# A change to a kernel

A Trainium2 kernel in raw Bass. Each change is traced through the code before it is run; then its result is given, and at the end why.

## The inputs

From the reference program:

~~~python
kernel_name = 'mk_decoder_preln_d2_seqx_r8_af3dd3'
~~~

The reference program's inputs, by name, type and shape:

~~~text
x: float32 [4, 512, 128]
ctx_1024: float32 [4, 77, 128]
fside_BxSxS2_0: float32 [4, 512, 77]
L0_attn_w_in: float32 [384, 128]
L0_attn_b_in: float32 [384]
L0_attn_w_out: float32 [128, 128]
L0_attn_b_out: float32 [128]
L0_xattn_Wq: float32 [128, 128]
L0_xattn_bq: float32 [128]
L0_xattn_Wk: float32 [128, 128]
L0_xattn_bk: float32 [128]
L0_xattn_Wv: float32 [128, 128]
L0_xattn_bv: float32 [128]
L0_xattn_beta_risk: float32 []
L0_xattn_beta_prio: float32 []
L0_xattn_beta_impl: float32 []
L0_ffn_gate_w: float32 [16, 128]
L0_ffn_w_gate: float32 [16, 128, 64]
L0_ffn_w_up: float32 [16, 128, 64]
L0_ffn_w_down: float32 [16, 64, 128]
L0_ffn_ws_gate: float32 [128, 64]
L0_ffn_ws_up: float32 [128, 64]
L0_ffn_ws_down: float32 [64, 128]
L1_attn_q_w: float32 [128, 128]
L1_attn_q_b: float32 [128]
L1_attn_k_w: float32 [128, 128]
L1_attn_k_b: float32 [128]
L1_attn_v_w: float32 [128, 128]
L1_attn_v_b: float32 [128]
L1_attn_conv_w: float32 [128, 1, 3]
L1_attn_conv_b: float32 [128]
L1_attn_out_w: float32 [128, 128]
L1_attn_out_b: float32 [128]
L1_xattn_gamma_media: float32 [128]
L1_xattn_beta_media: float32 [128]
L1_xattn_gamma_lat: float32 [128]
L1_xattn_beta_lat: float32 [128]
L1_xattn_Wq: float32 [128, 1024]
L1_xattn_bq: float32 [1024]
L1_xattn_Wkv: float32 [128, 2048]
L1_xattn_bkv: float32 [2048]
L1_xattn_Wo: float32 [1024, 128]
L1_xattn_bo: float32 [128]
L1_ffn_gate_weight: float32 [32, 128]
L1_ffn_e_score_correction_bias: float32 [32]
L1_ffn_experts_gate_up: float32 [32, 128, 128]
L1_ffn_experts_down: float32 [32, 128, 64]
L1_ffn_shared_gate_w: float32 [128, 128]
L1_ffn_shared_up_w: float32 [128, 128]
L1_ffn_shared_down_w: float32 [128, 128]
~~~

## The kernel

This version passes the check below. Parts that the changes do not touch are left out, as marked.

~~~python
from contextlib import ExitStack
import numpy as np
import concourse.bass as bass
from concourse import mybir
F32 = mybir.dt.float32
F32R = mybir.dt.float32r
BF16 = mybir.dt.bfloat16
ACT = mybir.ActivationFunctionType
ALU = mybir.AluOpType
AX_X = mybir.AxisListType.X
P = 128
B = 4
# ... lines 13 to 24 left out
BF16_ONE = 0x3F80
PARTS = 3
TERMS_Q = [0, 0, 0, 1, 1, 2]
TERMS_K = [0, 1, 2, 0, 1, 0]
KROWS = 96
SLOT_E = 33
ROUTE_ROWS = PARTS * SLOT_E
COLS = {}
_n = 0
for _name, _w in [("a_qkv", 3 * D), ("a_out", D), ("b_q", D), ("b_k", D), ("b_v", D), ("c_gate", 16),
                  ("c_gu", 9 * 2 * D), ("c_down", 9 * D), ("d_q", D), ("d_k", D), ("d_v", D), ("d_out", D),
                  ("e_q", XH * D), ("e_k", XH * D), ("e_vT", XH * D), ("e_o", XH * D), ("f_gate", 32),
                  ("f_gu", 17 * 2 * D), ("f_down", 17 * D)]:
    COLS[_name] = (_n, _n + _w)
    _n += _w
W_COLS = _n
COL = {}
for _name, _w in [("a_bq", 1), ("a_bk", 1), ("a_bv", 1), ("b_bq", 1), ("b_bk", 1), ("d_bq", 1), ("d_bk", 1),
                  ("conv_w", 3), ("conv_b", 1), ("g_lat", 1), ("b_lat", 1), ("g_med", 1), ("b_med", 1),
                  ("e_bo", 1), ("e_bq", XH), ("e_bk", XH), ("e_bv", XH)]:
    COL[_name] = (sum(w for _, w in COL.values()), _w)
N_COL = sum(w for _, w in COL.values())
ROW = {}
for _name, _w in [("a_bo", D), ("b_bv", D), ("d_bv", D), ("d_bo", D), ("g_lat", D), ("b_lat", D),
                  ("g_med", D), ("b_med", D), ("e_score", 32), ("betas", 3)]:
    ROW[_name] = (sum(w for _, w in ROW.values()), _w)
N_ROW = sum(w for _, w in ROW.values())
class Memory:
    def __init__(self, nc, ctx, prefix):
        self.nc, self.ctx, self.prefix = nc, ctx, prefix
    def sb(self, name, shape, dt=F32):
        return self.ctx.enter_context(self.nc.sbuf_tensor(self.prefix + name, shape, dt))
    def sem(self, name):
        return self.ctx.enter_context(self.nc.semaphore(self.prefix + name))
STAGE_SEMS = 55
SEM_SETS = [range(256 - 2 * STAGE_SEMS, 256 - STAGE_SEMS), range(256 - STAGE_SEMS, 256)]
class Stage(Memory):
    def __init__(self, nc, ctx, prefix, k):
        super().__init__(nc, ctx, prefix)
        self.ids = iter(SEM_SETS[k.stage % 2])
        self.last_set = SEM_SETS[(k.stage + 1) % 2] if k.stage else None
        k.stage += 1
    def sem(self, name):
        return self.ctx.enter_context(self.nc.semaphore(self.prefix + name, next(self.ids)))
    def clear_last(self, pool):
        if self.last_set:
            pool.sem_clear(self.last_set)
class Kept:
    pass
def wait_apart(eng, k, sem, value):
    eng.wait_ge(sem, value)
    eng.sem_inc(k.passed, 1)
def col(k, name, i=0, rows=P):
    at = COL[name][0] + i
    return k.cols[0:rows, at:at + 1]
def row(k, name, rows=P):
    at, w = ROW[name]
    return k.rows[0:rows, at:at + w]
def weight(k, name):
    a, b = COLS[name]
    return k.w[:, a:b]
class Norm:
    def __init__(self, m, name, batches=B, tiles=QT, rows=P):
        self.tiles, self.rows = tiles, rows
        n = batches * tiles
        self.stats = m.sb(name + "_stats", [P, n, 6])
        self.mv = m.sb(name + "_mean_var", [P, n, 2])
        self.var_eps = m.sb(name + "_var_eps", [P, n])
        self.rstd = m.sb(name + "_rstd", [P, n])
        self.minus_mean = m.sb(name + "_minus_mean", [P, n])
        self.shift = m.sb(name + "_shift", [P, n])
        self.out = m.sb(name + "_normed", [P, n, D])
        self.stats_done = m.sem(name + "_stats_done")
        self.aggregated = m.sem(name + "_aggregated")
        self.var_ready = m.sem(name + "_var_ready")
        self.rstd_ready = m.sem(name + "_rstd_ready")
        self.shift_ready = m.sem(name + "_shift_ready")
        self.ready = m.sem(name + "_ready")
        self.scalar_ready = m.sem(name + "_scalar_ready")
    def wait_ready(self, eng, b):
# ... lines 105 to 121 stand in the diff
def norm_rstd(pool, k, n, b):
    r, at = n.rows, slice(b * n.tiles, (b + 1) * n.tiles)
    pool.wait_ge(n.var_ready, b + 1)
    pool.tensor_tensor(n.rstd[0:r, at], n.var_eps[0:r, at], k.minus_half[0:r, 0:n.tiles],
                       ALU.pow).then_inc(n.rstd_ready, 1)
    if n.tiles > 1:
        pool.wait_ge(n.rstd_ready, b + 1)
        pool.tensor_tensor(n.shift[0:r, at], n.minus_mean[0:r, at], n.rstd[0:r, at],
                           ALU.mult).then_inc(n.shift_ready, 1)
def scalar_tiles(n):
    return n.tiles - n.tiles // 2
def norm_scalar(act, n, x):
    for b in range(B):
        act.wait_ge(n.shift_ready, b + 1)
        for t in range(b * n.tiles + scalar_tiles(n), (b + 1) * n.tiles):
            last = act.activation(n.out[:, t, :], x[:, t, :], ACT.Identity, bias=n.shift[:, t:t + 1],
                                  scale=n.rstd[:, t:t + 1])
        last.then_inc(n.scalar_ready, 1)
def norm_apply(dve, n, x, b):
    r = n.rows
    dve.wait_ge(n.rstd_ready, b + 1)
    for t in range(b * n.tiles, b * n.tiles + scalar_tiles(n)):
# ... lines 144 to 154 stand in the diff
    for q in range(QT):
        last = pe.transpose(k.ps[:, bank, q * P:(q + 1) * P], src[:, b * QT + q, :], k.ident[:, :])
    return last
RING = 4
PARTS_RING = 6
class Split:
    def __init__(self, m):
        self.full = m.sb("split_full", [P, RING, S])
        self.rest = m.sb("split_rest", [P, RING, S])
        self.parts = m.sb("split_parts", [P, PARTS_RING, PARTS, S], BF16)
        self.full_ready = m.sem("split_full_ready")
        self.high_ready = m.sem("split_high_ready")
        self.rest_ready = m.sem("split_rest_ready")
        self.mid_ready = m.sem("split_mid_ready")
        self.low_ready = m.sem("split_low_ready")
def split_scalar(act, s, widths, stored):
    for i in range(2 * B + 1):
        if i < 2 * B:
            w = widths[i % 2]
            act.wait_ge(s.full_ready, i + 1)
            if i >= PARTS_RING:
                act.wait_ge(stored[(i - PARTS_RING) // 2], 32)
            act.copy(s.parts[:, i % PARTS_RING, 0, 0:w], s.full[:, i % RING, 0:w]).then_inc(s.high_ready, 1)
        if i >= 1:
            j, w = i - 1, widths[(i - 1) % 2]
            act.wait_ge(s.rest_ready, j + 1)
            act.copy(s.parts[:, j % PARTS_RING, 1, 0:w], s.rest[:, j % RING, 0:w]).then_inc(s.mid_ready, 1)
def split_vector(dve, s, widths, make_full):
    for i in range(2 * B + 3):
        if i < 2 * B:
            if i >= RING:
                dve.wait_ge(s.rest_ready, i - RING + 1)
            make_full(i, s.full[:, i % RING, 0:widths[i % 2]]).then_inc(s.full_ready, 1)
        if 1 <= i <= 2 * B:
            j, w = i - 1, widths[(i - 1) % 2]
            dve.wait_ge(s.high_ready, j + 1)
            if j >= RING:
                dve.wait_ge(s.low_ready, j - RING + 1)
            dve.tensor_tensor(s.rest[:, j % RING, 0:w], s.full[:, j % RING, 0:w], s.parts[:, j % PARTS_RING, 0, 0:w],
                              ALU.subtract).then_inc(s.rest_ready, 1)
        if i >= 3:
            j, w = i - 3, widths[(i - 3) % 2]
            dve.wait_ge(s.mid_ready, j + 1)
            dve.tensor_tensor(s.parts[:, j % PARTS_RING, 2, 0:w], s.rest[:, j % RING, 0:w], s.parts[:, j % PARTS_RING, 1, 0:w],
                              ALU.subtract).then_inc(s.low_ready, 1)
def store_parts(sp, k, s, b, widths, stored):
    for i in (0, 1):
        sp.wait_ge(s.low_ready, 2 * b + i + 1)
        w = widths[i]
        sp.dma_start(k.scratch[i, b, :, :, 0:w].rearrange("c p t -> p c t"),
                     s.parts[:, (2 * b + i) % PARTS_RING, :, 0:w]).then_inc(stored[b], 16)
def load_stacks(sp, k, b, widths, stored, signal):
    sp.wait_ge(stored[b], 32)
    for term in range(len(TERMS_Q)):
        at = slice(HD * term, HD * (term + 1))
        for i, (stack, parts) in enumerate(((k.q_stack, TERMS_Q), (k.k_stack, TERMS_K))):
            w = widths[i]
            sp.dma_start(stack[at, b % 2, :, 0:w],
                         k.scratch[i, b, parts[term], :, 0:w].rearrange("(h d) t -> d h t", d=HD)
                         ).then_inc(signal, 16)
STACK_LOADED = 16 * 2 * len(TERMS_Q)
def load_weights(sp, k, name, lo, hi):
    sp.dma_start(k.w[:, lo:hi], k.w_dram[:, lo:hi]).then_inc(k.w_loaded[name], 16)
def attn0_project(nc, k):
    with ExitStack() as ctx:
        m = Stage(nc, ctx, "a_", k)
        n = Norm(m, "norm")
        s = Split(m)
        xT = n.out[:, :, :].rearrange("p (b q) d -> p b (q d)", b=B)
        in_psum, xT_ready = m.sem("x_in_psum"), m.sem("xT_ready")
        q_done, k_done, v_done = m.sem("q_done"), m.sem("k_done"), m.sem("v_done")
        ctx_done, ctx_copied, zeroed = m.sem("ctx_done"), m.sem("ctx_copied"), m.sem("zeroed")
        block = ctx.enter_context(nc.Block())
        scale = float(HD) ** -0.5
        wa = weight(k, "a_qkv")
        @block.sync
        def _(sp):
            x_dram = k.x_dram.rearrange("b (q p) d -> p (b q) d", p=P)
            for b in range(B):
                sp.dma_start(k.x[:, b * QT:(b + 1) * QT, :], x_dram[:, b * QT:(b + 1) * QT, :]
                             ).then_inc(k.x_loaded[b], 16)
            sp.dma_start(k.ident[:, :], k.ident_dram).then_inc(k.small_loaded, 16)
            sp.dma_start(k.cols[:, :], k.cols_dram).then_inc(k.small_loaded, 16)
            sp.dma_start(k.rows[:, :], k.rows_dram.partition_broadcast(P)).then_inc(k.small_loaded, 16)
            sp.dma_start(k.ctxT[:, :], k.ctxT_dram).then_inc(k.small_loaded, 16)
            load_weights(sp, k, "ab", 0, COLS["c_gate"][0])
            for b in range(B):
                store_parts(sp, k, s, b, (S, S), k.a_stored)
                if b == 0:
                    sp.wait_ge(zeroed, 2)
                    load_stacks(sp, k, 0, (S, S), k.a_stored, k.a_loaded[0])
        @block.gpsimd
        def _(pool):
            m.clear_last(pool)
            pool.memset(k.minus_half[:, :], -0.5).then_inc(k.constants_set, 1)
            pool.wait_ge(k.constants_set, 1)
            for b in range(B):
                norm_rstd(pool, k, n, b)
            for b in range(2):
                pool.memset(k.q_stack[0:KROWS, b, :, :].bitcast(F32), 0.0).then_inc(zeroed, 1)
                pool.memset(k.k_stack[0:KROWS, b, :, :].bitcast(F32), 0.0).then_inc(zeroed, 1)
        @block.vector
        def _(dve):
            for i in range(B + 1):
                if i < B:
                    dve.wait_ge(k.x_loaded[i], 16)
                    norm_statistics(dve, n, k.x, i)
                if i >= 1:
                    norm_apply(dve, n, k.x, i - 1)
            dve.wait_ge(ctx_done, 2)
            dve.tensor_tensor(k.ctx_v[0:C, :, :], k.ps[0:C, 7, :].rearrange("c (b d) -> c b d", b=B),
                              row(k, "b_bv", C).unsqueeze(1).broadcast_to([C, B, D]),
                              ALU.add).then_inc(ctx_copied, 1)
            def full(i, out):
                b = i // 2
                if i % 2 == 0:
                    dve.wait_ge(q_done, b + 1)
                    return dve.tensor_scalar(out, k.ps[:, 4 + b, :], col(k, "a_bq"), scale,
                                             ALU.add, ALU.mult)
                dve.wait_ge(k_done, b + 1)
                return dve.tensor_scalar(out, k.ps[:, b, :], col(k, "a_bk"), None, ALU.add)
            split_vector(dve, s, (S, S), full)
        @block.tensor
        def _(pe):
            pe.wait_ge(k.small_loaded, 64)
            pe.wait_ge(k.w_loaded["ab"], 16)
            pe.matmul(k.ps[:, 6, 0:B * C], weight(k, "b_k"), k.ctxT[:, :], start=True,
                      stop=True).then_inc(ctx_done, 1)
            for b in range(B):
                last = pe.matmul(k.ps[0:C, 7, b * D:(b + 1) * D], k.ctxT[:, b * C:(b + 1) * C],
                                 weight(k, "b_v"), start=True, stop=True)
            last.then_inc(ctx_done, 1)
            for i in range(B + 1):
                if i < B:
                    n.wait_ready(pe, i)
                    transpose_batch(pe, k, n.out, i, i).then_inc(in_psum, 1)
                if i == 0:
                    continue
                b = i - 1
                if b == 2:
                    pe.wait_ge(ctx_copied, 2)
                pe.wait_ge(xT_ready, b + 1)
                pe.matmul(k.ps[:, 4 + b, :], wa[:, 0:D], xT[:, b, :], start=True, stop=True).then_inc(q_done, 1)
                pe.matmul(k.ps[:, b, :], wa[:, D:2 * D], xT[:, b, :], start=True, stop=True).then_inc(k_done, 1)
            for b in range(B):
                pe.wait_ge(s.full_ready, 2 * b + 1)
                pe.matmul(k.ps[:, 4 + b, :], wa[:, 2 * D:3 * D], xT[:, b, :], start=True,
                          stop=True).then_inc(v_done, 1)
        @block.scalar
        def _(act):
            norm_scalar(act, n, k.x)
            act.wait_ge(ctx_done, 1)
            act.activation(k.ctx_kT[:, :], k.ps[:, 6, 0:B * C], ACT.Identity,
                           bias=col(k, "b_bk")).then_inc(ctx_copied, 1)
            for b in range(B):
                act.wait_ge(in_psum, b + 1)
                act.copy(xT[:, b, :], k.ps[:, b, :]).then_inc(xT_ready, 1)
            split_scalar(act, s, (S, S), k.a_stored)
            for b in range(B):
                act.wait_ge(v_done, b + 1)
                act.activation(k.vT[:, b, :], k.ps[:, 4 + b, :], ACT.Identity,
                               bias=col(k, "a_bv")).then_inc(k.v_ready, 1)
def attn0_heads(nc, k):
    with ExitStack() as ctx:
        m = Stage(nc, ctx, "ah_", k)
        minus_max = m.sb("minus_max", [P, B * H, QT])
        scored, max_ready, slots_free = m.sem("scored"), m.sem("max_ready"), m.sem("slots_free")
        stack_used = m.sem("stack_used")
        block = ctx.enter_context(nc.Block())
        PAIRS = H // 2
        @block.gpsimd
        def _(pool):
            m.clear_last(pool)
        @block.sync
        def _(sp):
            load_stacks(sp, k, 1, (S, S), k.a_stored, k.a_loaded[1])
            sp.dma_start(k.side[:, :, :], k.side_dram.rearrange("b (q p) c -> p (b q) c", p=P)
                         ).then_inc(k.side_loaded, 16)
            sp.dma_start(k.sel[:, :, :], k.sel_dram).then_inc(k.side_loaded, 16)
            sp.dma_start(k.ident16[:, :], k.ident16_dram).then_inc(k.side_loaded, 16)
            sp.dma_start(k.media[0:C, :, :], k.ctx_dram.rearrange("b c d -> c b d")
                         ).then_inc(k.media_loaded, 16)
            load_weights(sp, k, "cd", COLS["c_gate"][0], COLS["e_q"][0])
            load_weights(sp, k, "e", COLS["e_q"][0], COLS["f_gate"][0])
            load_weights(sp, k, "f", COLS["f_gate"][0], W_COLS)
            for b in range(2, B):
                sp.wait_ge(stack_used, b - 1)
                load_stacks(sp, k, b, (S, S), k.a_stored, k.a_loaded[b])
        @block.tensor
        def _(pe):
            for b in range(B):
                pe.wait_ge(k.a_loaded[b], STACK_LOADED)
# ... lines 347 to 459 left out
        last = pe.matmul(k.ps[:, bank, q * r.experts:(q + 1) * r.experts], xT[:, b, q * P:(q + 1) * P],
                         gate, start=True, stop=True)
# ... lines 462 to 470 left out
        last = pe.transpose(out[0:ROUTE_ROWS, q * P:(q + 1) * P],
                            r.parts[:, b * QT + q, :, :].rearrange("p c e -> p (c e)"), k.ident16[:, :])
    last.then_inc(r.turned, 1)
def attn0_out_xattn0(nc, k):
    with ExitStack() as ctx:
# ... lines 476 to 499 left out
        def _(pool):
            m.clear_last(pool)
            for b in range(B):
                at = slice(b * QT, (b + 1) * QT)
# ... lines 504 to 511 left out
        def _(dve):
            at = ROW["betas"][0]
            dve.tensor_tensor(beta[:, 0:1], k.rows[:, at:at + 1], k.rows[:, at + 1:at + 2],
# ... lines 515 to 517 left out
            dve.tensor_tensor(beta[:, 1:2], beta[:, 0:1], k.rows[:, at + 2:at + 3],
# ... lines 519 to 531 left out
            for b in range(B):
                at = slice(b * QT, (b + 1) * QT)
# ... lines 534 to 538 left out
            norm_all(dve, n, k.x, lambda b: dve.wait_ge(sem["x_ready"], b + 1))
# ... lines 540 to 545 left out
            for b in range(B):
                at = slice(b * QT, (b + 1) * QT)
# ... lines 548 to 554 left out
            for b in range(B):
                at = slice(b * QT, (b + 1) * QT)
# ... lines 557 to 566 left out
            norm_all(dve, n2, k.x, lambda b: dve.wait_ge(sem["x2_ready"], b + 1))
# ... lines 568 to 646 left out
def moe(nc, k, name, gu_name, down_name, units, store):
    with ExitStack() as ctx:
# ... lines 649 to 688 left out
        def _(pe):
# ... lines 690 to 695 left out
            def unit(p, buf, first=False):
                pe.wait_ge(weights_ready, p + 1)
                for b in range(B):
# ... lines 699 to 702 left out
                    for half, (slot, done) in enumerate(((slots[0], gate_done), (slots[1], up_done))):
                        if half == 1 and (not first or b >= 1):
                            pe.wait_ge(silu_done, n)
                        w = slice(half * D, (half + 1) * D)
# ... lines 707 to 756 left out
        def _(dve):
# ... lines 758 to 780 left out
            for b in range(B):
                at = slice(b * QT, (b + 1) * QT)
# ... lines 783 to 786 left out
        def _(sp):
            if store:
                out = k.out_dram.rearrange("b (q p) d -> p (b q) d", p=P)
                for b in range(B):
                    at = slice(b * QT, (b + 1) * QT)
# ... lines 792 to 794 left out
def attn1_project(nc, k):
    with ExitStack() as ctx:
# ... lines 797 to 825 left out
        def _(dve):
            norm_all(dve, n, k.x)
# ... lines 828 to 1041 left out
def attn1_out_latents(nc, k):
    with ExitStack() as ctx:
        m = Stage(nc, ctx, "e0_", k)
        n, n2 = Norm(m, "norm"), Norm(m, "latent")
        nm = Norm(m, "media", tiles=1, rows=C)
# ... lines 1047 to 1057 left out
        def _(pool):
            m.clear_last(pool)
            for b in range(B):
                at = slice(b * QT, (b + 1) * QT)
# ... lines 1062 to 1085 left out
            for b in range(B):
                at = slice(b * QT, (b + 1) * QT)
# ... lines 1088 to 1091 left out
        def _(dve):
# ... lines 1093 to 1101 left out
            norm_all(dve, nm, k.media, lambda b: dve.wait_ge(k.media_loaded, 16))
# ... lines 1103 to 1106 left out
            for b in range(B):
                at = slice(b * QT, (b + 1) * QT)
# ... lines 1109 to 1113 left out
            norm_all(dve, n, k.x, lambda b: dve.wait_ge(sem["x_ready"], b + 1))
            norm_all(dve, n2, n.out, lambda b: n.wait_ready(dve, b))
            for b in range(B):
                at = slice(b * QT, (b + 1) * QT)
# ... lines 1118 to 1121 left out
            for b in range(B):
                at = slice(b * QT, (b + 1) * QT)
# ... lines 1124 to 1127 left out
            for b in range(B):
                at = slice(b * QT, (b + 1) * QT)
# ... lines 1130 to 1142 left out
        def _(pe):
# ... lines 1144 to 1160 left out
            for g in range(2):
                pe.wait_ge(sem["media_low"], g + 1)
                for j in range(4):
                    h = slice((4 * g + j) * D, (4 * g + j + 1) * D)
# ... lines 1165 to 1173 left out
        def _(act):
# ... lines 1175 to 1180 left out
            for b in range(B):
                at = slice(b * QT, (b + 1) * QT)
# ... lines 1183 to 1189 left out
def xattn1_heads(nc, k):
    with ExitStack() as ctx:
# ... lines 1192 to 1262 left out
        def _(pe):
# ... lines 1264 to 1276 left out
            def scores(s, h, b, q):
                v, t = b % 2, slice(q * P, (q + 1) * P)
# ... lines 1279 to 1453 left out
        def _(dve):
# ... lines 1455 to 1471 left out
            def low_turned(u, b, q):
# ... lines 1473 to 1475 left out
                if q < QT:
                    at = slice(q * P, (q + 1) * P)
# ... lines 1478 to 1535 left out
def xattn1_out(nc, k):
    with ExitStack() as ctx:
# ... lines 1538 to 1549 left out
        def _(dve):
            for b in range(B):
                at = slice(b * QT, (b + 1) * QT)
# ... lines 1553 to 1556 left out
            norm_all(dve, n, k.x, lambda b: dve.wait_ge(sem["x_ready"], b + 1))
# ... lines 1558 to 1593 left out
def decoder(nc, x, ctx_token, ctxT, side, w, cols, rows, ident, ident16, sel, out):
# ... lines 1595 to 1597 left out
    k.w_dram, k.cols_dram, k.rows_dram, k.ident_dram = w, cols, rows, ident
    k.ident16_dram, k.sel_dram, k.out_dram = ident16.bitcast(BF16), sel.bitcast(BF16), out
    k.scratch = nc.dram_tensor("split_scratch", [2, B, PARTS, P, S], BF16).ap()
    with ExitStack() as ctx:
# ... lines 1602 to 1606 left out
        k.rows = m.sb("rows", [P, N_ROW])
# ... lines 1608 to 1611 left out
        k.x_loaded = [m.sem(f"x_loaded{b}") for b in range(B)]
# ... lines 1613 to 1673 left out
def pack(i):
# ... lines 1675 to 1730 left out
    return {
# ... lines 1732 to 1735 left out
        "rows": np.concatenate([r[n].reshape(-1) for n in ROW]),
# ... lines 1737 to 1750 left out
~~~

## The check

Each version is built for the chip and then run in the instruction-level simulator with its race detector on. The run must end, and the outputs must be finite and agree with the reference within bounds. A version can fail by a data race, a semaphore race, a deadlock, NaN or inf, wrong values, a read of memory that it has not written, or a refusal by the build. The simulator fills memory that was never written with NaN and refuses most reads of bytes that still belong to an earlier tile.

## Change 1, to the kernel above

~~~diff
--- before.py
+++ after.py
@@ -105,17 +105,20 @@
         eng.wait_ge(self.ready, b + 1)
         if self.tiles > 1:
             eng.wait_ge(self.scalar_ready, b + 1)
+def norm_tiles(n, b):
+    return range(b * n.tiles, (b + 1) * n.tiles)
 def norm_statistics(dve, n, x, b):
-    r, tiles = n.rows, range(b * n.tiles, (b + 1) * n.tiles)
-    for t in tiles:
-        last = dve.bn_stats(n.stats[0:r, t, :], x[0:r, t, :])
+    for t in norm_tiles(n, b):
+        last = dve.bn_stats(n.stats[0:n.rows, t, :], x[0:n.rows, t, :])
     last.then_inc(n.stats_done, 1)
+def norm_aggregate(dve, n, b):
     dve.wait_ge(n.stats_done, b + 1)
-    for t in tiles:
-        last = dve.bn_aggr(n.mv[0:r, t, :], n.stats[0:r, t, :])
+    for t in norm_tiles(n, b):
+        last = dve.bn_aggr(n.mv[0:n.rows, t, :], n.stats[0:n.rows, t, :])
     last.then_inc(n.aggregated, 1)
+def norm_variance(dve, n, b):
+    r, at = n.rows, slice(b * n.tiles, (b + 1) * n.tiles)
     dve.wait_ge(n.aggregated, b + 1)
-    at = slice(b * n.tiles, (b + 1) * n.tiles)
     if n.tiles > 1:
         dve.tensor_scalar(n.minus_mean[0:r, at], n.mv[0:r, at, 0], -1.0, None, ALU.mult)
     dve.tensor_scalar(n.var_eps[0:r, at], n.mv[0:r, at, 1], EPS, None, ALU.add).then_inc(n.var_ready, 1)
@@ -144,11 +147,17 @@
         last = dve.tensor_scalar(n.out[0:r, t, :], x[0:r, t, :], n.mv[0:r, t, 0:1], n.rstd[0:r, t:t + 1],
                                  ALU.subtract, ALU.mult)
     last.then_inc(n.ready, 1)
-def norm_all(dve, n, x, waits=None):
-    for b in range(B):
-        if waits:
-            waits(b)
-        norm_statistics(dve, n, x, b)
+def norm_all(dve, n, x, prepare=None):
+    for i in range(B + 1):
+        if i < B:
+            if prepare:
+                prepare(i)
+            norm_statistics(dve, n, x, i)
+        if i >= 1:
+            norm_aggregate(dve, n, i - 1)
+        if i >= 2:
+            norm_variance(dve, n, i - 2)
+    norm_variance(dve, n, B - 1)
     for b in range(B):
         norm_apply(dve, n, x, b)
 def transpose_batch(pe, k, src, b, bank):
~~~

### Trace

1. The diff by hunk.
   - Hunk 1 adds `norm_tiles(n, b)`, a range over the tiles of batch `b`.
   - Hunk 1 cuts the old `norm_statistics` into three functions. `norm_statistics` keeps the `bn_stats` loop into `n.stats` and `n.stats_done`. `norm_aggregate` takes the wait on `n.stats_done`, the `bn_aggr` loop into `n.mv` and `n.aggregated`. `norm_variance` takes the wait on `n.aggregated`, the writes of `n.minus_mean` and `n.var_eps`, and `n.var_ready`.
   - Hunk 2 rewrites `norm_all` as a staggered loop over `B + 1` trips plus a closing `norm_variance(dve, n, B - 1)`, and renames `waits` to `prepare`.
   - No shape, bank, semaphore name or allocation changes.

2. Hunk 1, operands. `norm_tiles` with `n.tiles = QT` and b = 0 gives tiles 0 to QT-1; with b = 3 it gives 3·QT to 4·QT-1. `n.stats` and `n.mv` hold `batches * tiles` = 4·QT entries, so the last index is inside. For the media norm, `tiles=1, rows=C`, the range is the single tile b, and `n.rows` stands where `r` stood. In `norm_variance`, `r` and `at` are both defined on its first line before use. The VectorE instructions are the same ones with the same operands, so no new engine or memory rule applies.

3. Hunk 2, run by hand with B = 4.
   - i = 0: prepare(0), statistics(0).
   - i = 1: prepare(1), statistics(1), aggregate(0).
   - i = 2: prepare(2), statistics(2), aggregate(1), variance(0).
   - i = 3: prepare(3), statistics(3), aggregate(2), variance(1).
   - i = 4: aggregate(3), variance(2).
   - After the loop: variance(3), then `norm_apply` for 0 to 3.
   Every batch gets each phase once, in ascending order.

4. Is a read after write on VectorE inside the new `norm_all` still closed by a semaphore? The Trainium skill's VectorE page says that the drain between two such instructions does not make a same-engine read-after-write safe, so a wait is needed. In `norm_aggregate`, `dve.wait_ge(n.stats_done, b + 1)` stands before the `bn_aggr` reads. Batch 0 waits for 1, and the first increment is the last `bn_stats` of batch 0; batch 1's increment may have come too, but it is later on a FIFO queue. In `norm_variance`, `dve.wait_ge(n.aggregated, b + 1)` stands before the reads of `n.mv`. Both closing lines moved together with their readers.

5. Does a reader of `n.mv`, `n.rstd` or `n.shift` lose an ordering in `norm_all`? `norm_apply` waits on `rstd_ready`, which GpSimd increments only after `pool.wait_ge(n.var_ready, b + 1)`, and `var_ready` follows the aggregate wait. GpSimd reads `n.minus_mean` for the shift; its writer is queued before the `var_eps` instruction on the FIFO that increments `var_ready`. That pair of lines stands in the same order as before. Closed for callers that go through `norm_all`.

6. Could the staggered loop make two engines wait on each other? `prepare(i)` waits for x of batch i while variance(i-2) is still ahead. Before the change, statistics of all four batches were queued before any `norm_apply`, and each batch's statistics also stood behind its own x wait. The new order delays variance(0) until x of batch 2 has arrived. Whether an x producer needs a norm result of the same stage lies in lines left out, but `norm_apply(0)` already stood behind the waits for all four x batches, so only GpSimd's or ScalarE's early use of variance moves. The printed lines show no such cycle.

7. Who else calls the functions that were cut? `attn0_project` does not go through `norm_all`. Its vector block holds:
   `for i in range(B + 1): if i < B: dve.wait_ge(k.x_loaded[i], 16); norm_statistics(dve, n, k.x, i)` and then `if i >= 1: norm_apply(dve, n, k.x, i - 1)`.
   Neither hunk touches this loop. Does something else in that stage call `norm_aggregate` or `norm_variance` on this `n`? The printed function is whole: its sync block issues DMAs, its GpSimd block calls `norm_rstd`, its ScalarE block calls `norm_scalar`, and its TensorE block calls `n.wait_ready`. No call to either new function appears. `norm_rstd` and `norm_apply` contain no increment of `var_ready` either.

8. Values in `attn0_project`, trip by trip.
   - i = 0: VectorE waits for `x_loaded[0]` at 16, runs QT `bn_stats`, and `stats_done` becomes 1. Nothing writes `n.mv`; `aggregated` stays 0 and `var_ready` stays 0.
   - i = 1: after x of batch 1, `stats_done` becomes 2. Then `norm_apply(dve, n, k.x, 0)` issues `dve.wait_ge(n.rstd_ready, 1)`.
   - GpSimd: after `constants_set` reaches 1, `norm_rstd(pool, k, n, 0)` stands at `pool.wait_ge(n.var_ready, 1)`. The only instruction that increments `var_ready` is the last line of `norm_variance`, which this stage never issues.
   So `rstd_ready` stays 0 and VectorE stops at trip i = 1.

9. Can the wait be met from elsewhere? `n.var_ready` is allocated by `Norm(m, "norm")` from this stage's semaphore set, and the stage is the first, so `last_set` is `None` and no clear runs. Later stages are built after this block and their instructions follow it on every queue. The other engines stop too: ScalarE at `act.wait_ge(n.shift_ready, 1)`, TensorE, after the ctx matmuls, at `n.wait_ready(pe, 0)`, and sync at `s.low_ready`. No engine can advance.

10. Could an earlier failure come before the hang? `n.mv` is unwritten in this stage, but its first reader, `norm_apply`, stands behind the stopped wait, so no uninitialised read happens. The accesses that do run (loads, `bn_stats`, the ctx matmuls, the `minus_half` memset) are unchanged and ordered as before. No operand is illegal, so no refusal is visible.

11. Weighing. The restaggered `norm_all` holds on the printed lines. The split of `norm_statistics` leaves `attn0_project` without aggregate and variance, and that stops GpSimd and VectorE on every schedule in the first stage. The forecast is a hang, GpSimd waiting for `var_ready` at 1 and VectorE for `rstd_ready` at 1.

Verdict before the run: it deadlocks (chance of passing: 3 in 100).

### Result

The version deadlocked.

~~~text
DeadlockException: Deadlock detected!
simulate(): machine quiescent with 41 timeline(s) still parked — deadlock:
  core 0 I-128: parked on SemWait { wait: SyncWait { sync_type: semaphore, id: 149, ant_name: Some("a_norm_rstd_ready"), wait_mode: sem_ge_imm, wait_value: Some(1), wait_reg: None }, receive_overhead_ns: 7 }
[cut]
~~~

## Trying a fix

Steps 7 and 8 found this fault. `I-128`, parked on `a_norm_rstd_ready` (id 149) at 1, is VectorE's wait in `norm_apply` for batch 0; the other 40 parked timelines are cut. The repair must issue both split-off phases in `attn0_project`, the only printed direct caller.

~~~diff
--- before.py
+++ after.py
@@ -269,4 +269,6 @@
                     dve.wait_ge(k.x_loaded[i], 16)
                     norm_statistics(dve, n, k.x, i)
+                    norm_aggregate(dve, n, i)
+                    norm_variance(dve, n, i)
                 if i >= 1:
                     norm_apply(dve, n, k.x, i - 1)
~~~

Each trip again raises `stats_done`, `aggregated` and `var_ready` once, in the order used before the change, so GpSimd can raise `rstd_ready` to 1 before `norm_apply(0)` needs it. No semaphore or space is added. The staggered `norm_all` now runs for the first time; its waits count increments of one in-order engine, so it should hold. The remaining risk is a left-out direct caller of `norm_statistics`, or a left-out producer that the new order blocks. Chance of passing: 92 in 100.

The patched version passed the check.

The run confirms that issuing both phases in `attn0_project` cures the fault; the patched version was not run on a chip. The split stays, but this stage's loop keeps its phase order from before the change and gains no staggering. The restaggered `norm_all` passed only together with the patch, in the callers of this kernel. The try says "the only printed direct caller", yet `norm_all` also calls `norm_statistics` directly, and already issues both phases. Its "Each trip" holds for trips 0 to 3: trip 4 of the loop raises none of the three semaphores and only applies batch 3. Its "increments of one in-order engine" fits the waits on `stats_done` and `aggregated`, which count VectorE's own increments; `norm_apply` waits for GpSimd's `rstd_ready`, and `prepare` may wait for a DMA, as with `k.media_loaded`.

## Why change 1 failed

The deciding rule comes from the code: a wait needs an increment that is issued. Before the change one call of `norm_statistics` ran all three phases, so the loop in `attn0_project` could not raise `stats_done` without raising `var_ready` too. A chip would hang too (not run): the Trainium skill's page on debugging hangs lists unsatisfiable semaphore waits as a cause.

The trace in hindsight. The verdict before the run was right. Step 7 decided it by looking at the caller that neither hunk touches, and step 8 ran that loop by hand. The recounts in steps 3 and 8 hold. Step 9's claim that the stage is the first rests on left-out lines of `decoder`; id 149 lies in `SEM_SETS[0]`, which agrees with it but does not prove it. Step 6 left open a cycle between an x producer and the staggered order. The patched version keeps that order in `norm_all`, with the wait for x of batch 2 ahead of variance(0), so its pass settles that doubt for the simulator.

To carry over. When a helper is split and its later phases move into one wrapper, list every caller of the old helper and check that each still issues every phase whose increment a remaining wait needs, on any engine.
